# Pacing of the look-ahead gathers on the GpSimd queue in a raw Bass edge-gated GNN layer

A Trainium2 kernel in raw Bass, reviewed for correctness before it was run.

## The reference

~~~python
import numpy as np
import jax
import jax.numpy as jnp
def _softmax(x, axis=-1):
    return jax.nn.softmax(x, axis=axis)
def _gelu(x):
    return jax.nn.gelu(x, approximate=True)
def _silu(x):
    return jax.nn.silu(x)
def _sigmoid(x):
    return jax.nn.sigmoid(x)
def _layernorm(x, axis=-1, eps=1e-05):
    m = jnp.mean(x, axis=axis, keepdims=True)
    v = jnp.var(x, axis=axis, keepdims=True)
    return (x - m) / jnp.sqrt(v + eps)
def _scatter_add(tgt, idx, src, axis=0):
    return tgt.at[idx].add(src)
def _segment_sum(src, seg, n):
    return jax.ops.segment_sum(src, seg, n)
kernel_name = 'mk_gnn_preln_d1_gnn_r8_15a96f'
def setup_inputs(seed: int=0):
    np.random.seed(seed)
    _w = jnp.asarray
    def _rec_inputs():
        import jax
        import jax.numpy as jnp
        _gk = jax.random.key(seed)
        x = -0.0005121 + 1.001 * jax.random.normal(jax.random.fold_in(_gk, 1), (12500, 64), jnp.float32)
        _s = jax.random.randint(jax.random.fold_in(_gk, 2), (200000,), 0, 12500, jnp.int32)
        _d = jax.random.randint(jax.random.fold_in(_gk, 3), (200000,), 0, 12500, jnp.int32)
        _loop = jnp.arange(12500, dtype=jnp.int32)
        src = jnp.concatenate([_s, _d, _loop])
        dst = jnp.concatenate([_d, _s, _loop])
        _o = jnp.argsort(dst, stable=True)
        src = src[_o]
        dst = dst[_o]
        edge_attr_32 = -5.3897e-05 + 0.999841 * jax.random.normal(jax.random.fold_in(_gk, 11), (412500, 32), jnp.float32)
        return (x, src, dst, edge_attr_32)
    x, src, dst, edge_attr_32 = _rec_inputs()
    def _L0_gnn_setup():
        import jax, jax.numpy as jnp
        import numpy as np
        N = 6250
        E = 100000
        IN_DIM = 64
        OUT_DIM = 64
        PE_DIM = 32
        HID = 64
        gelu = lambda t: jax.nn.gelu(t, approximate=False)
        key = jax.random.key(seed)
        ks = jax.random.split(key, 12)
        def lin(k, fan_in, fan_out):
            bound = 1.0 / np.sqrt(fan_in)
            kw, kb = jax.random.split(k)
            W = jax.random.uniform(kw, (fan_in, fan_out), jnp.float32, -bound, bound)
            b = jax.random.uniform(kb, (fan_out,), jnp.float32, -bound, bound)
            return (W, b)
        x = jax.random.normal(ks[0], (N, IN_DIM), jnp.float32)
        pe_val = jax.random.normal(ks[1], (E, PE_DIM), jnp.float32)
        pe_index = jax.random.randint(ks[2], (2, E), 0, N, jnp.int64 if jax.config.jax_enable_x64 else jnp.int32)
        W0, b0 = lin(ks[3], PE_DIM, HID)
        W1, b1 = lin(ks[4], HID, HID)
        W2, b2 = lin(ks[5], HID, HID)
        W3, b3 = lin(ks[6], HID, IN_DIM)
        Wo, bo = lin(ks[7], IN_DIM, OUT_DIM)
        return {'x': x, 'pe_val': pe_val, 'pe_index': pe_index, 'W0': W0, 'b0': b0, 'W1': W1, 'b1': b1, 'W2': W2, 'b2': b2, 'W3': W3, 'b3': b3, 'Wo': Wo, 'bo': bo}
    _L0_gnn_all = _L0_gnn_setup()
    _L0_gnn_in = {k: v for k, v in _L0_gnn_all.items() if k in ('W0', 'b0', 'W1', 'b1', 'W2', 'b2', 'W3', 'b3', 'Wo', 'bo')}
    del _L0_gnn_all
    return {'x': x, 'src': src, 'dst': dst, 'edge_attr_32': edge_attr_32, 'L0_gnn_W0': _L0_gnn_in['W0'], 'L0_gnn_b0': _L0_gnn_in['b0'], 'L0_gnn_W1': _L0_gnn_in['W1'], 'L0_gnn_b1': _L0_gnn_in['b1'], 'L0_gnn_W2': _L0_gnn_in['W2'], 'L0_gnn_b2': _L0_gnn_in['b2'], 'L0_gnn_W3': _L0_gnn_in['W3'], 'L0_gnn_b3': _L0_gnn_in['b3'], 'L0_gnn_Wo': _L0_gnn_in['Wo'], 'L0_gnn_bo': _L0_gnn_in['bo']}
def reference(x, src, dst, edge_attr_32, L0_gnn_W0, L0_gnn_b0, L0_gnn_W1, L0_gnn_b1, L0_gnn_W2, L0_gnn_b2, L0_gnn_W3, L0_gnn_b3, L0_gnn_Wo, L0_gnn_bo):
    import jax
    import jax.numpy as jnp
    def _L0_gnn_ref(x, pe_val, pe_index, W0, b0, W1, b1, W2, b2, W3, b3, Wo, bo):
        import jax, jax.numpy as jnp
        import numpy as np
        N = 6250
        E = 100000
        IN_DIM = 64
        OUT_DIM = 64
        PE_DIM = 32
        HID = 64
        gelu = lambda t: jax.nn.gelu(t, approximate=False)
        h0 = pe_val @ W0 + b0
        h = gelu(h0) @ W1 + b1
        h = gelu(h) @ W2 + b2
        h0 = h0 + h
        score = h0 @ W3 + b3
        src, dst = (pe_index[0], pe_index[1])
        msg = x[src] * score
        n = x.shape[0]
        sums = jax.ops.segment_sum(msg, dst, num_segments=n)
        cnt = jax.ops.segment_sum(jnp.ones((msg.shape[0], 1), msg.dtype), dst, num_segments=n)
        wV = sums / jnp.maximum(cnt, 1.0)
        return wV @ Wo + bo
    edge_index = jnp.stack([src, dst])
    h = jnp.maximum(_layernorm(x, axis=-1), 0.0)
    x = x + _L0_gnn_ref(h, edge_attr_32, edge_index, L0_gnn_W0, L0_gnn_b0, L0_gnn_W1, L0_gnn_b1, L0_gnn_W2, L0_gnn_b2, L0_gnn_W3, L0_gnn_b3, L0_gnn_Wo, L0_gnn_bo)
    return x
_drawn_inputs = setup_inputs
def setup_inputs(seed=0):
    import zlib
    import numpy as np
    out = dict(_drawn_inputs(seed))
    spreads = {}
    factors = {'L0_gnn_b0': 4.477,
     'L0_gnn_W1': 8.0,
     'L0_gnn_b1': 8.0,
     'L0_gnn_W2': 8.0,
     'L0_gnn_b2': 4.844,
     'L0_gnn_b3': 3.051}
    for name, (base, spread) in spreads.items():
        noise = np.random.default_rng([zlib.crc32(name.encode()), seed]).standard_normal(out[name].shape)
        drawn = base * np.exp(spread * noise) if base else spread * noise
        out[name] = jnp.asarray(drawn.astype(out[name].dtype))
    for name, factor in factors.items():
        out[name] = (out[name] * factor).astype(out[name].dtype)
    return out
~~~

## The kernel before

This version passed the check below.

~~~python
from contextlib import ExitStack
import concourse.bass as bass
from concourse import mybir
F32 = mybir.dt.float32
I32 = mybir.dt.int32
ALU = mybir.AluOpType
ACT = mybir.ActivationFunctionType
AX_X = mybir.AxisListType.X
P = 128
N = 12500
D = 64
DE = 32
E = 412500
TILES = 8
HALF = TILES // 2 * P
BLOCK = TILES * P
NB = -(-E // BLOCK)
LAST_TILES = TILES - (NB * BLOCK - E) // P
assert LAST_TILES >= TILES - 1
WIN = 64
DC = D + 1
NP = 125
NC = N // NP
LATE_TILES = 4
N_EARLY = N - LATE_TILES * NP
EP = N_EARLY // NC
EARLY_BLOCKS = -(-NB * (N_EARLY + NP) // N)
EPS = 1e-5
G_RING = 16
IDX_GROUP = 8
IDX_GROUPS = 4
IN_RING = 4
RAW = 6
LN_ROWS = 25
CHUNKS = -(-NB // P)
C_W1 = 0
C_W0 = C_W1 + P
C_FOLD = C_W0 + P
C_W3 = C_FOLD + D + DE + 1
C_B0 = C_W3 + D
C_B1 = C_B0 + 1
C_WO = C_B1 + 1
C_E = C_WO + DC
C_B3 = C_E + D + DE + 1
C_BO = C_B3 + D
C_ALL = C_BO + D
def edge_gated_layer(nc, x, edges, src, dst, dst_rows, weights, out):
    with ExitStack() as ctx:
        def sb(name, shape, dt=F32):
            return ctx.enter_context(nc.sbuf_tensor(name, shape, dt))
        def psum(name):
            return ctx.enter_context(nc.psum_tensor(name, [P, 512], F32))
        def sem(name):
            return ctx.enter_context(nc.semaphore(name))
        h_dram = nc.dram_tensor("h_rows", [N, D], F32, kind="Internal").ap()
        bounds_dram = nc.dram_tensor("block_bounds", [2, CHUNKS * P], I32, kind="Internal").ap()
        wp = sb("wp", [P, C_ALL])
        w_last = sb("w_last", [D + DE + 1, D])
        w1 = wp[:, C_W1:C_W1 + P]
        w0 = wp[0:2 * DE, C_W0:C_W0 + P]
        b0 = wp[:, C_B0:C_B0 + 1]
        wo = wp[0:DC, C_WO:C_WO + DC]
        bo = wp[0:NP, C_BO:C_BO + D]
        xs = sb("xs", [NP, NC, D])
        x_late = sb("x_late", [NP, LATE_TILES, D])
        y_late = sb("y_late", [NP, LATE_TILES, D])
        acc = sb("acc", [DC, N + WIN])
        ln_d = sb("ln_d", [P, 4, LN_ROWS, D])
        ln_sq = sb("ln_sq", [P, 2, LN_ROWS, D])
        ln_sum = sb("ln_sum", [P, 4, LN_ROWS])
        ln_var = sb("ln_var", [P, 4, LN_ROWS])
        ln_std = sb("ln_std", [P, 4, LN_ROWS])
        dst_i = sb("dst_i", [P, NB, TILES], I32)
        dst_rel = dst_i[:, :, :].bitcast(F32)
        rows_i = sb("rows_i", [P, 2, BLOCK], I32)
        bounds = sb("bounds", [P, 2, CHUNKS], I32)
        base_b = sb("base_b", [P, NB], I32)
        top = rows_i[0:1, 0, 0:NB]
        span = sb("span", [1, NB], I32)
        late = sb("late", [1, 1], I32)
        widest = sb("widest", [1, 1], I32)
        iota_i = sb("iota_i", [P, WIN], I32)
        iota = sb("iota", [P, WIN])
        idx = sb("idx", [P, IDX_GROUPS, IDX_GROUP, TILES], I32)
        pair = sb("pair", [2 * DE, IN_RING, HALF])
        act_in = sb("act_in", [D + DE + 1, IN_RING, 2, HALF])
        g1 = sb("g1", [P, 2, HALF])
        rows = sb("rows", [P, G_RING, TILES, D])
        hot = ln_sq[:, :, 0:TILES, :]
        msg = sb("msg", [P, 2, TILES, DC])
        fill = sb("fill", [P, 2])
        shifted = sb("shifted", [P, TILES])
        ps_h0 = [psum("ps_h0a"), psum("ps_h0b")]
        ps_h1 = [psum("ps_h1a"), psum("ps_h1b")]
        ps_s = [psum("ps_sa"), psum("ps_sb")]
        ps_w = [psum("ps_wa"), psum("ps_wb")]
        x_in = [sem(f"x_in{c}") for c in range(4)]
        x_late_in = sem("x_late_in")
        weights_in = sem("weights_in")
        rows_in = [sem(f"rows_in{c}") for c in range(2)]
        bounds_out = sem("bounds_out")
        base_in = sem("base_in")
        dst_in = sem("dst_in")
        h_out = sem("h_out")
        y_out = sem("y_out")
        set_up = sem("set_up")
        fill_ready = sem("fill_ready")
        ones_ready = sem("ones_ready")
        acc_zero = sem("acc_zero")
        ln_step = sem("ln_step")
        ln_centred = sem("ln_centred")
        ln_squared = sem("ln_squared")
        ln_var_ready = sem("ln_var_ready")
        ln_std_ready = sem("ln_std_ready")
        h_ready = sem("h_ready")
        raw_ready = sem("raw_ready")
        fold_done = sem("fold_done")
        w_last_ready = sem("w_last_ready")
        bounds_step = sem("bounds_step")
        bounds_ready = sem("bounds_ready")
        plan_ready = sem("plan_ready")
        pair_in = [sem(f"pair_in{s}") for s in range(IN_RING)]
        attr_in = [sem(f"attr_in{s}") for s in range(IN_RING)]
        idx_in = [sem(f"idx_in{q}") for q in range(IDX_GROUPS)]
        gathered = [sem(f"gathered{s}") for s in range(G_RING)]
        h0_done = sem("h0_done")
        g1_done = sem("g1_done")
        h1_done = sem("h1_done")
        g2_done = sem("g2_done")
        score_done = sem("score_done")
        gathers_begun = sem("gathers_begun")
        first_hot = sem("first_hot")
        added = sem("added")
        msg_done = sem("msg_done")
        sums_done = sem("sums_done")
        acc_done = sem("acc_done")
        win_hot = sem("win_hot")
        win_shift = sem("win_shift")
        windows_ended = sem("windows_ended")
        win_sums = sem("win_sums")
        x_biased = sem("x_biased")
        proj_done = sem("proj_done")
        cnt_ready = sem("cnt_ready")
        y_mul = sem("y_mul")
        y_ready = sem("y_ready")
        x_nodes = x.rearrange("(p c) d -> p c d", p=NP)
        h_nodes = h_dram.rearrange("(p c) d -> p c d", p=NP)
        y_nodes = out[0:N_EARLY, :].rearrange("(p c) d -> p c d", p=EP)
        LN_STEPS = NC // LN_ROWS
        jobs = [(LN_ROWS, NP)] * LN_STEPS + [(2 * TILES, P)] * (RAW // 2)
        ln_y = ln_d[0:EP, :, :, :].rearrange("p k n d -> p (k n) d")
        PER = 512 // DC
        groups = [(c, min(PER, NC - c)) for c in range(0, NC, PER)]
        def blocks_loop(eng, first, end, unroll, step):
            turns = (end - first) // unroll
            if turns < 2:
                turns = 0
            else:
                with eng.Fori(0, turns) as i:
                    for u in range(unroll):
                        step(i * unroll + (first + u), first + u)
            for b in range(first + turns * unroll, end):
                step(b, b)
        def uses(b, ring):
            return (b >> ring.bit_length() - 1) + 1
        def tiles_of(b):
            return LAST_TILES if isinstance(b, int) and b == NB - 1 else TILES
        block = ctx.enter_context(nc.Block())
        @block.sync
        def _(sp):
            def load_idx(group, part, n=IDX_GROUP):
                sp.dma_start(idx[:, part, 0:n, :],
                             src[bass.ds(group * IDX_GROUP, n), :, :].rearrange("b p t -> p b t")
                             ).then_inc(idx_in[part], 16)
            def load_pair(b, s):
                sp.dma_start(pair[:, s % IN_RING, :],
                             edges[one(b), :, :, :].rearrange("o g f j -> (o g f) j")
                             ).then_inc(pair_in[s % IN_RING], 16)
            def load_attr(b, s):
                sp.dma_start(act_in[D:D + DE, s % IN_RING, :, :],
                             edges[one(b), :, :, :].rearrange("o g f j -> f (o g) j")
                             ).then_inc(attr_in[s % IN_RING], 16)
            load_idx(0, 0)
            for c in range(LN_STEPS):
                cols = slice(c * LN_ROWS, (c + 1) * LN_ROWS)
                sp.dma_start(xs[:, cols, :], x_nodes[:, cols, :]).then_inc(x_in[c], 16)
            for part in range(1, IDX_GROUPS):
                load_idx(part, part)
            sp.dma_start(wp[:, :], weights).then_inc(weights_in, 16)
            for b in range(2):
                load_pair(b, b)
                load_attr(b, b)
            sp.dma_start(dst_i[:, :, :], dst).then_inc(dst_in, 16)
            for c in range(CHUNKS):
                n = len(range(c, NB, CHUNKS))
                if c >= 2:
                    sp.wait_ge(bounds_step, 1 + 2 * (c - 1))
                sp.dma_start(rows_i[0:n, c % 2, :], dst_rows[c:NB:CHUNKS, :]
                             ).then_inc(rows_in[c % 2], 16)
            for b in range(2, IN_RING):
                load_pair(b, b)
                load_attr(b, b)
            sp.dma_start(x_late[:, :, :], x[N_EARLY:N, :].rearrange("(t p) d -> p t d", p=NP)
                         ).then_inc(x_late_in, 16)
            sp.wait_ge(bounds_step, 1 + 2 * CHUNKS)
            sp.dma_start(bounds_dram.rearrange("m (p c) -> p m c", p=P), bounds[:, :, :]
                         ).then_inc(bounds_out, 16)
            sp.wait_ge(bounds_out, 16)
            sp.dma_start(base_b[:, :], bounds_dram[0:1, 0:NB].broadcast_to([P, NB])
                         ).then_inc(base_in, 16)
            sp.dma_start(top[:, :], bounds_dram[1:2, 0:NB]).then_inc(base_in, 16)
            def ahead(b, s):
                sp.wait_ge(h0_done, b + 1)
                load_pair(b + IN_RING, s + IN_RING)
                sp.wait_ge(score_done, b + 1)
                load_attr(b + IN_RING, s + IN_RING)
            GROUPS = -(-NB // IDX_GROUP)
            TURNS = GROUPS // IDX_GROUPS - 1
            def group_ahead(group, part, n=IDX_GROUP):
                for u in range(IDX_GROUP):
                    ahead(group * IDX_GROUP + u, u)
                sp.wait_ge(msg_done, group * IDX_GROUP + IDX_GROUP)
                load_idx(group + IDX_GROUPS, part, n)
            with sp.Fori(0, TURNS) as i:
                for part in range(IDX_GROUPS):
                    group_ahead(i * IDX_GROUPS + part, part)
            for group in range(TURNS * IDX_GROUPS, GROUPS - IDX_GROUPS):
                group_ahead(group, group % IDX_GROUPS,
                            min(IDX_GROUP, NB - (group + IDX_GROUPS) * IDX_GROUP))
            for b in range((GROUPS - IDX_GROUPS) * IDX_GROUP, NB - IN_RING):
                ahead(b, b)
            for half in range(2):
                k0, k1 = half * len(groups) // 2, (half + 1) * len(groups) // 2
                c0, c1 = groups[k0][0], sum(groups[k1 - 1])
                sp.wait_ge(y_ready, k1)
                sp.dma_start(y_nodes[:, c0:c1, :], ln_y[:, c0:c1, :]).then_inc(y_out, 16)
            sp.wait_ge(y_ready, len(groups) + 1)
            sp.dma_start(out[N_EARLY:N, :].rearrange("(t p) d -> p t d", p=NP), y_late[:, :, :]
                         ).then_inc(y_out, 16)
            sp.wait_ge(y_out, 16 * 3)
            sp.wait_ge(h_out, 16 * LN_STEPS)
        @block.gpsimd
        def _(pool):
            pool.iota(iota_i[:, :], pattern=[[1, WIN]], base=0, channel_multiplier=0
                      ).then_inc(set_up, 1)
            def gather(b, s, table):
                slot, part, at = s % G_RING, s // IDX_GROUP % IDX_GROUPS, s % IDX_GROUP
                if at == 0:
                    pool.wait_ge(idx_in[part], uses(b, IDX_GROUP * IDX_GROUPS) * 16)
                pool.sem_inc(gathers_begun, 1)
                for t in range(tiles_of(b)):
                    pool.indirect_dma_start(
                        rows[:, slot, t, :], None, table,
                        bass.IndirectOffsetOnAxis(ap=idx[:, part, at, t:t + 1], axis=0),
                    ).then_inc(gathered[slot], 16)
            for b in range(RAW):
                gather(b, b, x)
            pool.wait_ge(h_out, 16 * LN_STEPS)
            for b in range(RAW, G_RING):
                gather(b, b, h_dram)
            def gather_ahead(b, s):
                pool.wait_ge(msg_done, b + 1)
                pool.wait_ge(gathered[(s + G_RING - 1) % G_RING],
                             uses(b + G_RING - 1, G_RING) * 16 * TILES)
                gather(b + G_RING, s + G_RING, h_dram)
            blocks_loop(pool, 0, NB - G_RING, IDX_GROUP * IDX_GROUPS, gather_ahead)
        @block.scalar
        def _(act):
            def ln_act(k, n, parts):
                act.wait_ge(ln_centred, k + 1)
                if k >= 2:
                    act.wait_ge(ln_var_ready, k - 1)
                act.activation(ln_sq[0:parts, k % 2, 0:n, :], ln_d[0:parts, k % 4, 0:n, :],
                               ACT.Square).then_inc(ln_squared, 1)
            def ln_root(k, n, parts):
                act.wait_ge(ln_var_ready, k + 1)
                act.activation(ln_std[0:parts, k % 4, 0:n], ln_var[0:parts, k % 4, 0:n],
                               ACT.Sqrt).then_inc(ln_std_ready, 1)
            def store_h(k):
                act.wait_ge(h_ready, k + 1)
                cols = slice(k * LN_ROWS, (k + 1) * LN_ROWS)
                act.dma_start(h_nodes[:, cols, :], ln_d[0:NP, k % 4, :, :]).then_inc(h_out, 16)
            def gelus(b, s):
                act.wait_ge(h0_done, b + 1)
                act.activation(g1[:, s % 2, :], ps_h0[s % 2][:, :], ACT.Gelu, bias=b0
                               ).then_inc(g1_done, 1)
                act.wait_ge(h1_done, b + 1)
                for g in range(2):
                    act.activation(act_in[0:D, s % IN_RING, g, :],
                                   ps_h1[s % 2][g * D:(g + 1) * D, :], ACT.Gelu,
                                   bias=wp[g * D:(g + 1) * D, C_B1:C_B1 + 1]
                                   ).then_inc(g2_done, 1)
            act.wait_ge(fill_ready, 1)
            act.activation(act_in[D + DE:D + DE + 1, :, :, :].rearrange("p s g j -> p (s g j)"),
                           fill[D + DE:D + DE + 1, 1:2].to_broadcast([1, IN_RING * 2 * HALF]),
                           ACT.Copy).then_inc(ones_ready, 1)
            for k in range(LN_STEPS + 1):
                if k < LN_STEPS:
                    ln_act(k, *jobs[k])
                if k >= 1:
                    ln_root(k - 1, *jobs[k - 1])
                if k >= 2:
                    store_h(k - 2)
            store_h(LN_STEPS - 1)
            act.wait_ge(weights_in, 16)
            gelus(0, 0)
            act.activation(acc[:, :], fill[0:DC, 0:1].to_broadcast([DC, N + WIN]), ACT.Copy
                           ).then_inc(acc_zero, 1)
            for k in range(LN_STEPS, len(jobs) + 1):
                if k < len(jobs):
                    ln_act(k, *jobs[k])
                if k > LN_STEPS:
                    ln_root(k - 1, *jobs[k - 1])
            blocks_loop(act, 1, NB, IN_RING, gelus)
        @block.tensor
        def _(pe):
            pe.wait_ge(weights_in, 16)
            pe.matmul(ps_s[0][0:D + DE + 1, 0:D], wp[:, C_FOLD:C_FOLD + D + DE + 1],
                      wp[:, C_W3:C_W3 + D], start=True, stop=False)
            pe.matmul(ps_s[0][0:D + DE + 1, 0:D], wp[0:1, C_E:C_E + D + DE + 1],
                      wp[0:1, C_B3:C_B3 + D], start=False, stop=True).then_inc(fold_done, 1)
            def first(b, s):
                pe.wait_ge(pair_in[s % IN_RING], uses(b, IN_RING) * 16)
                pe.matmul(ps_h0[s % 2][:, :], w0, pair[:, s % IN_RING, :], start=True, stop=True
                          ).then_inc(h0_done, 1)
            def second(b, s):
                pe.wait_ge(g1_done, b + 1)
                pe.matmul(ps_h1[s % 2][:, :], w1, g1[:, s % 2, :], start=True, stop=True
                          ).then_inc(h1_done, 1)
            def last(b, s):
                pe.wait_ge(attr_in[s % IN_RING], uses(b, IN_RING) * 16)
                pe.wait_ge(g2_done, (b + 1) * 2)
                for t in range(TILES):
                    g, j = t % 2, t // 2
                    mm = pe.matmul(ps_s[s % 2][:, t * D:(t + 1) * D],
                                   act_in[:, s % IN_RING, g, j * P:(j + 1) * P],
                                   w_last[:, :], start=(t == 0), stop=(t == TILES - 1),
                                   skip_group_check=True)
                mm.then_inc(score_done, 1)
            def sums(b, s, window, onehot):
                n = tiles_of(b)
                for t in range(n):
                    last = pe.matmul(window, msg[:, s % 2, t, :], onehot[:, t, :],
                                     start=(t == 0), stop=(t == n - 1))
                return last
            def narrow(b, s):
                pe.wait_ge(msg_done, b + 1)
                if s == 0:
                    pe.wait_ge(first_hot, 1)
                sums(b, s, ps_w[s % 2][0:DC, 0:WIN], hot[:, s % 2, :, :]).then_inc(sums_done, 1)
            def wide(b, s):
                pe.wait_ge(msg_done, b + 1)
                spanned = pe.value_load(span[0:1, one(b)], min_val=0, max_val=N)
                with pe.Fori(0, (spanned >> WIN.bit_length() - 1) + 1) as w:
                    pe.wait_ge(win_hot, w + 1)
                    sums(b, s, ps_w[0][0:DC, 0:WIN], hot[:, 0, :, :]).then_inc(win_sums, 1)
            def project_early():
                pe.wait_ge(acc_done, 1)
                for k, (c, n) in enumerate(groups):
                    if k >= 2:
                        pe.wait_ge(y_mul, k - 1)
                    for j in range(n):
                        mm = pe.matmul(ps_h1[k % 2][0:EP, j * DC:(j + 1) * DC],
                                       acc[:, c + j:c + j + (EP - 1) * NC + 1:NC], wo,
                                       start=(j == 0), stop=(j == n - 1), skip_group_check=True)
                    mm.then_inc(proj_done, 1)
                pe.wait_ge(y_mul, len(groups))
            def project_late():
                pe.wait_ge(acc_done, 2)
                for t in range(LATE_TILES):
                    at = N_EARLY + t * NP
                    mm = pe.matmul(ps_h1[0][0:NP, t * DC:(t + 1) * DC], acc[:, at:at + NP], wo,
                                   start=(t == 0), stop=(t == LATE_TILES - 1), skip_group_check=True)
                mm.then_inc(proj_done, 1)
            def steps(first_block, end, summed):
                def step(b, s):
                    second(b, s)
                    first(b + 1, s + 1)
                    summed(b - 1, s - 1)
                    last(b, s)
                blocks_loop(pe, first_block, end, IN_RING, step)
            def finish(summed):
                second(NB - 1, NB - 1)
                summed(NB - 2, NB - 2)
                last(NB - 1, NB - 1)
                summed(NB - 1, NB - 1)
            first(0, 0)
            second(0, 0)
            first(1, 1)
            pe.wait_ge(w_last_ready, 1)
            pe.wait_ge(ones_ready, 1)
            last(0, 0)
            second(1, 1)
            first(2, 2)
            last(1, 1)
            pe.wait_ge(plan_ready, 1)
            flag = pe.value_load(widest[0:1, 0:1], min_val=0, max_val=N)
            with pe.If(flag < WIN):
                narrow(0, 0)
                steps(2, EARLY_BLOCKS + 1, narrow)
                project_early()
                steps(EARLY_BLOCKS + 1, NB - 1, narrow)
                finish(narrow)
            with pe.Else():
                wide(0, 0)
                steps(2, NB - 1, wide)
                finish(wide)
                project_early()
            project_late()
        @block.vector
        def _(dve):
            own = [0]
            def chained(ins):
                own[0] += 1
                ins.then_inc(ln_step, 1)
                dve.wait_ge(ln_step, own[0])
            dve.memset(fill[:, 0:1], 0.0)
            dve.memset(fill[:, 1:2], 1.0).then_inc(fill_ready, 1)
            dve.memset(msg[:, :, :, D:DC], 1.0)
            dve.memset(bounds[:, :, :], 0).then_inc(bounds_step, 1)
            dve.wait_ge(set_up, 1)
            dve.tensor_copy(iota[:, :], iota_i[:, :]).then_inc(set_up, 1)
            def source(k):
                if k < LN_STEPS:
                    return xs[:, k * LN_ROWS:(k + 1) * LN_ROWS, :]
                n = jobs[k][0]
                flat = rows[:, 0:RAW, :, :].rearrange("p b t d -> p (b t) d")
                return flat[:, (k - LN_STEPS) * n:(k - LN_STEPS + 1) * n, :]
            def centre(k):
                n, parts = jobs[k]
                d, s = ln_d[0:parts, k % 4, 0:n, :], ln_sum[0:parts, k % 4, 0:n]
                if k < LN_STEPS:
                    dve.wait_ge(x_in[k], 16)
                else:
                    per = RAW // (len(jobs) - LN_STEPS)
                    for b in range((k - LN_STEPS) * per, (k - LN_STEPS + 1) * per):
                        dve.wait_ge(gathered[b], 16 * TILES)
                    dve.wait_ge(h_out, 16 * LN_STEPS)
                chained(dve.tensor_reduce(s, source(k), AX_X, ALU.add))
                chained(dve.tensor_scalar(s, s, 1.0 / D, None, ALU.mult))
                dve.tensor_tensor(d, source(k), s.unsqueeze(2).to_broadcast([parts, n, D]),
                                  ALU.subtract).then_inc(ln_centred, 1)
            def variance(k):
                n, parts = jobs[k]
                v = ln_var[0:parts, k % 4, 0:n]
                dve.wait_ge(ln_squared, k + 1)
                chained(dve.tensor_reduce(v, ln_sq[0:parts, k % 2, 0:n, :], AX_X, ALU.add))
                dve.tensor_scalar(v, v, 1.0 / D, EPS, ALU.mult, ALU.add).then_inc(ln_var_ready, 1)
            def finish(k):
                n, parts = jobs[k]
                d, r = ln_d[0:parts, k % 4, 0:n, :], ln_std[0:parts, k % 4, 0:n]
                dve.wait_ge(ln_std_ready, k + 1)
                dve.wait_ge(ln_centred, k + 1)
                chained(dve.reciprocal(r, r))
                to = d if k < LN_STEPS else source(k)
                dve.scalar_tensor_tensor(out=to, in0=d, scalar=0.0,
                                         in1=r.unsqueeze(2).to_broadcast([parts, n, D]),
                                         op0=ALU.max, op1=ALU.mult
                                         ).then_inc(h_ready if k < LN_STEPS else raw_ready, 1)
            iota_tiles = iota[:, :].unsqueeze(1).to_broadcast([P, TILES, WIN])
            def one_hot(to, rel):
                return dve.tensor_tensor(to, rel.unsqueeze(2).to_broadcast([P, TILES, WIN]),
                                         iota_tiles, ALU.is_equal)
            def message(b, s):
                dve.wait_ge(score_done, b + 1)
                n = tiles_of(b)
                dve.wait_ge(gathered[s % G_RING], (uses(b, G_RING) - 1) * 16 * TILES + 16 * n)
                dve.tensor_tensor(msg[:, s % 2, 0:n, 0:D],
                                  ps_s[s % 2][:, 0:n * D].rearrange("p (t d) -> p t d", d=D),
                                  rows[:, s % G_RING, 0:n, :], ALU.mult).then_inc(msg_done, 1)
            def rel_of(b):
                return dst_rel[:, one(b), :].rearrange("p o t -> p (o t)")
            centre(0)
            for k in range(LN_STEPS):
                if k + 1 < LN_STEPS:
                    centre(k + 1)
                variance(k)
                finish(k)
            for c in range(CHUNKS):
                n = len(range(c, NB, CHUNKS))
                dve.wait_ge(rows_in[c % 2], 16 * (c // 2 + 1))
                if c == 0:
                    dve.wait_ge(bounds_step, 1)
                dve.tensor_reduce(bounds[0:n, 0, c:c + 1], rows_i[0:n, c % 2, :], AX_X, ALU.min
                                  ).then_inc(bounds_step, 1)
                dve.tensor_reduce(bounds[0:n, 1, c:c + 1], rows_i[0:n, c % 2, :], AX_X, ALU.max
                                  ).then_inc(bounds_step, 1)
            dve.wait_ge(fold_done, 1)
            dve.tensor_copy(w_last[:, :], ps_s[0][0:D + DE + 1, 0:D]).then_inc(w_last_ready, 1)
            centre(LN_STEPS)
            for k in range(LN_STEPS, len(jobs)):
                if k + 1 < len(jobs):
                    centre(k + 1)
                variance(k)
                finish(k)
                if k == LN_STEPS:
                    dve.wait_ge(raw_ready, 1)
                    message(0, 0)
            dve.wait_ge(base_in, 32)
            chained(dve.tensor_tensor(span[:, :], top[:, :], base_b[0:1, :], ALU.subtract))
            chained(dve.tensor_reduce(widest[:, :], span[:, :], AX_X, ALU.max))
            chained(dve.tensor_reduce(late[:, :], base_b[0:1, EARLY_BLOCKS:NB], AX_X, ALU.min))
            chained(dve.tensor_scalar(late[:, :], late[:, :], -1.0, float(N_EARLY + WIN - 1),
                                      ALU.mult, ALU.add))
            dve.tensor_tensor(widest[:, :], widest[:, :], late[:, :], ALU.max
                              ).then_inc(plan_ready, 1)
            dve.wait_ge(dst_in, 16)
            chained(dve.tensor_tensor(dst_rel, dst_i[:, :, :],
                                      base_b[:, :].unsqueeze(2).to_broadcast([P, NB, TILES]),
                                      ALU.subtract))
            dve.wait_ge(acc_zero, 1)
            dve.wait_ge(set_up, 2)
            dve.wait_ge(raw_ready, len(jobs) - LN_STEPS)
            dve.wait_ge(plan_ready, 1)
            def bias_residual():
                dve.tensor_tensor(xs[0:EP, :, :], xs[0:EP, :, :],
                                  bo[0:EP].unsqueeze(1).to_broadcast([EP, NC, D]), ALU.add
                                  ).then_inc(x_biased, 1)
                dve.wait_ge(x_late_in, 16)
                dve.tensor_tensor(x_late[:, :, :], x_late[:, :, :],
                                  bo.unsqueeze(1).to_broadcast([NP, LATE_TILES, D]), ALU.add
                                  ).then_inc(x_biased, 1)
            def output(k, got, n, parts, y, residual):
                dve.wait_ge(proj_done, k + 1)
                got = got[0:parts, 0:n * DC].rearrange("p (j d) -> p j d", d=DC)
                cnt = ln_sum[0:parts, k % 4, 0:n]
                dve.tensor_scalar(cnt.unsqueeze(2), got[:, :, D:DC], 1.0, None, ALU.max
                                  ).then_inc(cnt_ready, 1)
                dve.wait_ge(cnt_ready, 2 * k + 1)
                dve.reciprocal(cnt, cnt).then_inc(cnt_ready, 1)
                dve.wait_ge(cnt_ready, 2 * k + 2)
                dve.tensor_tensor(y, got[:, :, 0:D], cnt.unsqueeze(2).to_broadcast([parts, n, D]),
                                  ALU.mult).then_inc(y_mul, 1)
                dve.wait_ge(y_mul, k + 1)
                dve.tensor_tensor(y, y, residual, ALU.add).then_inc(y_ready, 1)
            def output_early():
                dve.sem_inc(acc_done, 1)
                dve.wait_ge(x_biased, 2)
                for k, (c, n) in enumerate(groups):
                    output(k, ps_h1[k % 2], n, EP, ln_y[:, c:c + n, :], xs[0:EP, c:c + n, :])
            def output_late():
                dve.sem_inc(acc_done, 1)
                output(len(groups), ps_h1[0], LATE_TILES, NP, y_late[:, :, :], x_late[:, :, :])
            def add_window(b, s):
                base = dve.value_load(base_b[0:1, one(b)], min_val=0, max_val=N - 1)
                dve.wait_ge(sums_done, b + 1)
                if s > 0:
                    dve.wait_ge(added, b)
                place = acc[:, bass.ds(base, WIN)]
                dve.tensor_tensor(place, place, ps_w[s % 2][0:DC, 0:WIN], ALU.add
                                  ).then_inc(added, 1)
            def narrow(b, s):
                one_hot(hot[:, s % 2, :, :], rel_of(b))
                message(b, s)
            def program_narrow():
                one_hot(hot[:, 0, :, :], rel_of(0)).then_inc(first_hot, 1)
                narrow(1, 1)
                add_window(0, 0)
                bias_residual()
                def step(b, s):
                    narrow(b, s)
                    add_window(b - 1, s - 1)
                blocks_loop(dve, 2, EARLY_BLOCKS + 1, G_RING, step)
                dve.wait_ge(added, EARLY_BLOCKS)
                output_early()
                blocks_loop(dve, EARLY_BLOCKS + 1, NB, G_RING, step)
                add_window(NB - 1, NB - 1)
                dve.wait_ge(added, NB)
            def wide(b, s):
                if s > 0:
                    message(b, s)
                base = dve.value_load(base_b[0:1, one(b)], min_val=0, max_val=N - 1)
                spanned = dve.value_load(span[0:1, one(b)], min_val=0, max_val=N)
                dve.tensor_copy(shifted[:, :], rel_of(b)).then_inc(win_shift, 1)
                with dve.Fori(0, (spanned >> WIN.bit_length() - 1) + 1) as w:
                    dve.wait_ge(win_shift, w * 2 + 1)
                    one_hot(hot[:, 0, :, :], shifted[:, :]).then_inc(win_hot, 1)
                    dve.wait_ge(win_hot, w + 1)
                    dve.tensor_scalar(shifted[:, :], shifted[:, :], float(-WIN), None, ALU.add
                                      ).then_inc(win_shift, 1)
                    dve.wait_ge(win_sums, w + 1)
                    at = nc.s_assert_within(
                        base + w * WIN, min_val=0, max_val=N,
                        skip_runtime_bounds_check_because="w * WIN is at most the block's span")
                    place = acc[:, bass.ds(at, WIN)]
                    dve.tensor_tensor(place, place, ps_w[0][0:DC, 0:WIN], ALU.add
                                      ).then_inc(win_shift, 1)
                dve.wait_ge(win_shift, ((spanned >> WIN.bit_length() - 1) + 1) * 2 + 1)
                dve.sem_inc(windows_ended, 1)
                dve.sem_clear(win_shift)
                dve.sem_clear(win_hot)
                dve.sem_clear(win_sums)
            flag = dve.value_load(widest[0:1, 0:1], min_val=0, max_val=N)
            with dve.If(flag < WIN):
                program_narrow()
            with dve.Else():
                bias_residual()
                wide(0, 0)
                blocks_loop(dve, 1, NB, G_RING, wide)
                output_early()
            output_late()
def one(b):
    return bass.ds(b, 1)
def kernel(x, src, dst, edge_attr_32, L0_gnn_W0, L0_gnn_b0, L0_gnn_W1, L0_gnn_b1, L0_gnn_W2,
           L0_gnn_b2, L0_gnn_W3, L0_gnn_b3, L0_gnn_Wo, L0_gnn_bo):
    import numpy as np
    import concourse.bacc as bacc
    from concourse.bass_utils import run_bass_kernel_spmd
    def padded(a, value):
        out = np.full((NB * BLOCK, *a.shape[1:]), value, a.dtype)
        out[:E] = a
        return out
    src, dst = np.asarray(src), np.asarray(dst)
    edges = padded(np.asarray(edge_attr_32), 0).reshape(NB, 2, HALF, DE).transpose(0, 1, 3, 2)
    tiled = lambda a: a.reshape(NB, 2, TILES // 2, P).transpose(0, 3, 2, 1).reshape(NB, P, TILES)
    dst_all = padded(dst, N)
    w = np.zeros((P, C_ALL), np.float32)
    for g in range(2):
        w[g * D:(g + 1) * D, C_W1 + g * D:C_W1 + (g + 1) * D] = L0_gnn_W1
        w[g * DE:(g + 1) * DE, C_W0 + g * D:C_W0 + (g + 1) * D] = L0_gnn_W0
        w[g * D:(g + 1) * D, C_W3:C_W3 + D] = L0_gnn_W3
        w[g * D:(g + 1) * D, C_B0] = L0_gnn_b0
        w[g * D:(g + 1) * D, C_B1] = L0_gnn_b1
    w[0:D, C_FOLD:C_FOLD + D] = np.asarray(L0_gnn_W2).T
    w[0:D, C_FOLD + D:C_FOLD + D + DE] = np.asarray(L0_gnn_W0).T
    w[0:D, C_FOLD + D + DE] = L0_gnn_b0
    w[D:2 * D, C_FOLD + D + DE] = L0_gnn_b2
    w[0:D, C_WO:C_WO + D] = L0_gnn_Wo
    w[D, C_WO + D] = 1.0
    w[0, C_E + D + DE] = 1.0
    w[0, C_B3:C_B3 + D] = L0_gnn_b3
    w[:, C_BO:C_BO + D] = L0_gnn_bo
    arrays = {
        "x": np.ascontiguousarray(x),
        "edges": np.ascontiguousarray(edges),
        "src": np.ascontiguousarray(tiled(padded(src, 0))),
        "dst": np.ascontiguousarray(tiled(dst_all).transpose(1, 0, 2)),
        "dst_rows": dst_all.reshape(NB, BLOCK),
        "weights": w,
    }
    nc = bacc.Bacc("TRN2", target_bir_lowering=False, num_devices=1)
    args = {n: nc.dram_tensor(f"in_{n}", a.shape, mybir.dt.from_np(a.dtype), kind="ExternalInput").ap()
            for n, a in arrays.items()}
    out = nc.dram_tensor("out", (N, D), F32, kind="ExternalOutput").ap()
    edge_gated_layer(nc, **args, out=out)
    got = run_bass_kernel_spmd(nc, [{f"in_{n}": a for n, a in arrays.items()}], core_ids=[0])
    return got.results[0]["out"]
~~~

## The change

The GpSimd queue keeps a ring of 16 blocks of gathered node rows ahead of the message step. Previously each look-ahead gather also waited for the preceding block's gathers to land, so only one block was in flight in the steady state. This version drops that wait, so a block's gathers are issued as soon as its ring slot is free. A one-column GpSimd memset into a new scratch tensor, `tick`, now stands between the slot wait and the indirect DMAs.

~~~diff
--- before.py
+++ after.py
@@ -88,8 +88,9 @@
         rows = sb("rows", [P, G_RING, TILES, D])
         hot = ln_sq[:, :, 0:TILES, :]
         msg = sb("msg", [P, 2, TILES, DC])
         fill = sb("fill", [P, 2])
+        tick = sb("tick", [P, 1])
         shifted = sb("shifted", [P, TILES])
         ps_h0 = [psum("ps_h0a"), psum("ps_h0b")]
         ps_h1 = [psum("ps_h1a"), psum("ps_h1b")]
         ps_s = [psum("ps_sa"), psum("ps_sb")]
@@ -259,10 +260,9 @@
             for b in range(RAW, G_RING):
                 gather(b, b, h_dram)
             def gather_ahead(b, s):
                 pool.wait_ge(msg_done, b + 1)
-                pool.wait_ge(gathered[(s + G_RING - 1) % G_RING],
-                             uses(b + G_RING - 1, G_RING) * 16 * TILES)
+                pool.memset(tick[:, :], 0.0)
                 gather(b + G_RING, s + G_RING, h_dram)
             blocks_loop(pool, 0, NB - G_RING, IDX_GROUP * IDX_GROUPS, gather_ahead)
         @block.scalar
         def _(act):
~~~

## The check

The check is the build for the chip, then a run in the instruction-level simulator with its race detector on. The run must end, and the outputs must be finite and agree with the reference within bounds. The ways it can end:

A. it passes
B. a data race: two accesses to the same memory (SBUF, PSUM or DRAM) that nothing orders, a PSUM bank conflict among them
C. a semaphore race: a wait that different increments can meet, or an increment or clear that is not ordered with a wait and can change what the wait sees
D. deadlock or hang: instructions wait on each other for ever, whether the build finds the cycle, the simulator stops, or the run times out
E. NaN or inf turns up in an output or on the way
F. wrong values: finite, but they differ from the reference by more than the check allows
G. a read of memory that was never written or still holds another tile's data, or an access out of bounds
H. the build refuses the kernel: no space, an operand or instruction that the hardware rules do not allow, or a check of the builder such as low-precision accumulation
I. the chip stops the program with an error

## The review, before the run

The edit does two things. It removes a wait on `gathered[...]` from `gather_ahead`, and it adds `pool.memset(tick[:, :], 0.0)` to every trip.

**What the removed wait protected**

- `rows` slot reuse is safe. Block b+16 overwrites the slot of block b. `pool.wait_ge(msg_done, b + 1)` remains, and `message(b)` increments `msg_done` only after its own `gathered[s % G_RING]` wait and its read of `rows`. This covers both the earlier gather's write and the DVE read.
- `gathered` counts are safe. Each use adds 8·16 = 128, and DVE waits for `(uses-1)*128 + 16*n`. The next increments on a slot come from gathers issued after `msg_done` ≥ b+1, hence after that wait. The last block, 402, has 7 tiles and is waited at +112.
- `idx` reuse is safe. SP reloads a part only after `msg_done` ≥ group·8+8, so all eight blocks of that group have been gathered. Pool still waits on `idx_in[part]` when `at == 0`, and the gather prologue is unchanged.
- `h_dram` is safe. `pool.wait_ge(h_out, 16 * LN_STEPS)` precedes every gather from it.
- Outstanding gathers are still at most 16 blocks, or 128 indirect DMAs. The prologue could already reach that bound. The removed wait closes no dependency cycle.

The removed wait was therefore a throttle, and losing it exposes no tensor.

**Space and operand rules**

- The SBUF tensors add up to about 212,350 bytes per partition if each is rounded to 32 bytes, `tick` included. The Trainium skill's SBUF page leaves about 208 KiB, or 212,992 bytes. It fits, narrowly.
- An fp32 `[P, 1]` memset on GpSimd into SBUF is an ordinary instruction. `tick` is never read, so no value or NaN can come from it.

**The new write**

`tick` is one buffer of one column, written on each of NB − G_RING = 387 trips. The memset has no `then_inc`, and nothing waits for its completion.

Take trips b and b+1. Between the two memsets stand `sem_inc(gathers_begun, 1)`, eight indirect DMAs, sometimes an `idx_in` wait, and `wait_ge(msg_done, b + 2)`. That count comes from DVE for a block gathered long before, so it says nothing about memset b. The sequencer increment of `gathers_begun` is not a completion signal, and nobody waits on it. The DMAs touch other memory, and their completions are not awaited before memset b+1.

Only program order on one engine separates the two writes to the same 128 words. The Trainium skill's GPSIMD page says completion does not hold back the next Pool instruction. On silicon each core rewrites only its own partitions with the same zero, so the value is harmless. A race detector that asks for a semaphore between conflicting accesses will still see two unordered writes.

The rest of the kernel suggests the detector does ask for this on one engine:

- `dve.wait_ge(bounds_step, 1)` stands between the DVE memset of `bounds` and the DVE reduction that overwrites a column of it, a pure write after write.
- `dve.wait_ge(win_hot, w + 1)` separates a DVE read of `shifted` from a DVE overwrite of it.
- `chained` puts a wait after each dependent DVE instruction.

No DVE, ACT or Pool pair in the earlier version conflicts without such a wait. PE accumulation groups are the only exception. The earlier Pool code had a single compute write, `iota_i`, so this question never arose there.

The place that deserves the least trust is `pool.memset(tick[:, :], 0.0)` in the loop. A `then_inc` on it with a wait before the next memset would close the gap, as would dropping the memset. The remaining doubt is whether the detector accepts in-order writes from one engine, in which case the version passes.

Chances: A 36%, B 53%, C 2%, D 3%, E 0.5%, F 1%, G 0.5%, H 3%, I 1%.

Forecast: B

## The result

The version failed with a data race.

~~~text
RaceCondition: Single-core race (core 0)
WRITE(tick) without proper synchronization with prior op WRITE(tick) which is Pool instruction #135, but this WRITE is only synchronized with Pool instructions through #6.
Prior Instruction I-1107 :  PL Memset wait:S[msg_done]>=R[Pool_tmp_1104] out=[dt.float32@tick_set:[[1, 128], [1, 1]]] mode=Const constant=0 
Current Instruction I-1145 :  PL Memset wait:S[msg_done]>=R[Pool_tmp_1142] out=[dt.float32@tick_set:[[1, 128], [1, 1]]] mode=Const constant=0 
~~~

## The repair

A later version passed the same check. Against the failing version:

~~~diff
--- before.py
+++ after.py
@@ -130,6 +130,7 @@
         g2_done = sem("g2_done")
         score_done = sem("score_done")
         gathers_begun = sem("gathers_begun")
+        ticked = sem("ticked")
         first_hot = sem("first_hot")
         added = sem("added")
         msg_done = sem("msg_done")
@@ -261,7 +262,9 @@
                 gather(b, b, h_dram)
             def gather_ahead(b, s):
                 pool.wait_ge(msg_done, b + 1)
-                pool.memset(tick[:, :], 0.0)
+                pool.sem_inc(gathers_begun, 1)
+                pool.memset(tick[:, :], 0.0).then_inc(ticked, 1)
+                pool.wait_ge(ticked, b + 1)
                 gather(b + G_RING, s + G_RING, h_dram)
             blocks_loop(pool, 0, NB - G_RING, IDX_GROUP * IDX_GROUPS, gather_ahead)
         @block.scalar
~~~

## Which parts matter

Each of these was run through the same check:

- only the part of the repair at lines 133 to 133 (from `first_hot = sem("first_hot")`) of the failing version: failed with a data race, as before

## Why

The line at fault is `pool.memset(tick[:, :], 0.0)` in `gather_ahead`. It runs once per look-ahead trip, always writes the same `[P, 1]` column, and carries no `then_inc`. No wait in the kernel is therefore on its own completion.

NB is 403, so `blocks_loop(pool, 0, NB - G_RING, IDX_GROUP * IDX_GROUPS, gather_ahead)` covers 387 trips: a loop of 12 turns with 32 copies of the step each, then 3 trips written out singly. Every copy contains its own memset of `tick`.

From one trip to the next, Pool runs this sequence:

1. `pool.wait_ge(msg_done, b + 1)`, then the memset.
2. The gather of block b+16: possibly an `idx_in` wait, the `gathers_begun` increment, and eight indirect DMAs.
3. `msg_done` for b+2, then the next memset.

None of these steps reports the first memset. `msg_done` is raised by DVE for a block gathered long before. `gathers_begun` is never waited on. The DMAs of block b+16 signal `gathered`, and Pool no longer waits on that.

The message shows this directly. Both instructions are `PL Memset` on `tick_set`, and each has only a `msg_done` wait. Their thresholds sit in registers, so both come from the runtime loop, where `b` is not a Python integer. The earlier write is Pool instruction #135, and the later one is synchronised only "through #6". Program order on Pool did not count as synchronisation for these two writes.

**The repair.** Three lines do the work together.

- `ticked = sem("ticked")` declares the semaphore.
- `pool.memset(tick[:, :], 0.0).then_inc(ticked, 1)` ties an increment to the completion of the memset.
- `pool.wait_ge(ticked, b + 1)` makes Pool wait for it in the same trip.

Trip b makes the (b+1)-th increment, since `ticked` rises once per trip, both in the loop and in the tail. Only the memset raises it, and nothing clears it. The wait is therefore met exactly when the memset of that trip is done, and the next memset comes later in the same queue. This is a real ordering and does not merely quiet the report.

The partial run shows that the declaration alone fails as before, so the change inside `gather_ahead` is what matters.

The added `pool.sem_inc(gathers_begun, 1)` has no part in the ordering as the code reads, because nothing waits on `gathers_begun`. No run tried the repair without it, so its irrelevance is a reading and not a result. Deleting the memset and `tick` altogether should also remove the race (not run).

**What is not the fault.** The repaired version does not restore the dropped `gathered` wait, and it passes. The ring of `rows`, the `idx` groups and the `gathered` counts thus hold without that throttle under this check.

**What stays open.** The evidence does not say which instruction #6 is, which unrolled copies the two reported memsets are, or whether keeping the old `gathered` wait in front of the memset would have counted as ordering.

## On a chip

Probably only the checker objects: nothing reads `tick`, and every write stores the same 0.0. The Trainium skill's GPSIMD page has each core serve its own 16 partitions of every instruction, so an overlap of two memsets cannot change a value; no chip run is shown.

## The review in hindsight

The forecast and the cause were right. The deciding step was "The memset has no `then_inc`, and nothing waits for its completion", followed by going through everything between two memsets and finding that `msg_done` "says nothing about memset b".

What turned this into a forecast of failure was the comparison with the rest of the kernel, above all `dve.wait_ge(bounds_step, 1)`, which separates two writes on the same engine. That was indirect evidence about the detector, and the doubt left over, whether in-order writes from one engine are accepted, was stated openly. The run answered it for these Pool memsets.

The review also cleared the removed `gathered` wait, and the repaired version bears that out by passing without it. Of its two suggested cures, the `then_inc` with a wait is the one that was used.

## What to carry to other kernels

When a change adds a DVE, ACT or Pool compute instruction that writes one fixed buffer inside a loop, look for something that shows that write finished before the next one, such as an increment on that instruction and a wait on it, even if both writes are on the same engine and nobody reads the result. A wait on another engine's progress does not cover it unless that progress depends on the write in question having finished. Declaring a semaphore orders nothing; the increment can go on the instruction itself, but not on a separate `sem_inc` right after it, which does not show that it has finished, and the wait count must match it trip by trip.
